# A change to a kernel

A Trainium2 kernel in raw Bass. Each change is traced through the code before it is run; then its result is given, and at the end why.

## The inputs

From the reference program:

~~~python
kernel_name = 'mk_xattn_ffn_d1_seqx_r4_5a5a89'
~~~

The reference program's inputs, by name, type and shape:

~~~text
x: float32 [4, 512, 256]
ctx_1024: float32 [4, 512, 256]
L0_xattn_Wq: float32 [256, 256]
L0_xattn_bq: float32 [256]
L0_xattn_Wk: float32 [256, 256]
L0_xattn_bk: float32 [256]
L0_xattn_Wv: float32 [256, 256]
L0_xattn_bv: float32 [256]
L0_xattn_Wo: float32 [256, 256]
L0_xattn_bo: float32 [256]
L0_ffn_w1: float32 [1024, 256]
L0_ffn_b1: float32 [1024]
L0_ffn_w2: float32 [256, 1024]
L0_ffn_b2: float32 [256]
~~~

## The kernel

This version passes the check below. Parts that the changes do not touch are left out, as marked.

~~~python
from contextlib import ExitStack
import concourse.bass as bass
from concourse import mybir
ALU = mybir.AluOpType
ACT = mybir.ActivationFunctionType
AX = mybir.AxisListType
F32 = mybir.dt.float32
F32R = mybir.dt.float32r
BF16 = mybir.dt.bfloat16
P = 128
B, S, D = 4, 512, 256
H, DH = 16, 16
F = 1024
REACH = 64
EPS = 1e-5
BIG = 3.0e38
C = D // P
TT = S // P
FC = F // P
QB = 32
NB = S // QB
WB = 2 * REACH // QB + 1
WIN = WB * QB
UNITS = 4
HU = H // UNITS
PER_BANK = 3
NWIN = UNITS * NB
STEPS = -(-NWIN // PER_BANK)
AHEAD = 3
RING = 6
TPAD = REACH // QB
TJ = NB + 2 * TPAD
SCALE = DH ** -0.5
C_IDENT, C_QUAD, C_HEAD, C_DELTA, C_EDGE = 0, 128, 256, 264, 296
C_END = C_EDGE + 2 * QB
def windows_of(t):
    return [(n // NB, n % NB, n - PER_BANK * t)
            for n in range(PER_BANK * t, min(PER_BANK * (t + 1), NWIN))]
def runs_of(t):
    out = []
    for u, j, slot in windows_of(t):
        if out and out[-1][0] == u:
            out[-1][2] += 1
        else:
            out.append([u, j, 1, slot])
    return out
def finished_blocks(t):
    out = []
    for u, j, n, _ in runs_of(t):
        before = max(0, j - TPAD)
        after = NB if j + n == NB else max(0, j + n - TPAD)
        if after > before:
            out.append((u, before, after))
    return out
def last_step(u):
    return (NB * (u + 1) - 1) // PER_BANK
class Banks:
    def __init__(self, names):
        self.place, self.uses = {}, [0] * 8
        for name, i in names:
            self.place[name] = (i, self.uses[i])
            self.uses[i] += 1
T1_AT = (12, 15)
HALF = S // 2
def bank_uses(prefetch, attention=True, weights=False):
    next_scores = [(("scores of next", t), t) for t in range(AHEAD)]
    if not attention:
        return Banks([(("k", 0), 3), (("k", 1), 4), (("v", 0), 5), (("v", 1), 0), (("norm1_t", 0), 1),
                      (("norm1_t", 1), 2), (("q", 0), 3), (("q", 1), 4)] + next_scores)
    names = []
    for t in range(AHEAD, STEPS):
        names.append((("scores", t), t % RING))
        for u in range(UNITS):
            if t - AHEAD - 1 == (NB * u) // PER_BANK:
                names.append((("context", u), 6 + u % 2))
        if prefetch and t in T1_AT:
# ... lines 77 to 86 left out
def hidden_pieces(last):
    if last:
        return [(n, n % FC, slice(HALF * (n // FC), HALF * (n // FC + 1))) for n in range(2 * FC)]
    return [(n, n, slice(0, S)) for n in range(FC)]
SECOND_AT = 2
DVE_OWN = 60
def xattn_ffn_kernel(nc, x, ctx_t, wq_t, wk_t, wv_t, wo_t, w1_t, w2_t, cols, rows, consts, out):
    START, FIRST = bank_uses(True, attention=False), bank_uses(True, weights=True)
    LOOP, LAST = bank_uses(True), bank_uses(False)
    with ExitStack() as ctx:
        def sb(name, shape, dt=F32):
            return ctx.enter_context(nc.sbuf_tensor(name, shape, dt))
        def sem(name):
            return ctx.enter_context(nc.semaphore(name))
        bank = [ctx.enter_context(nc.psum_tensor(f"bank{i}", [P, 512], F32)) for i in range(8)]
        wq = sb("wq", [P, C, D])
        wk = sb("wk", [P, C, D])
        wv = sb("wv", [P, C, D])
        wo = sb("wo", [P, C, D])
        raw = sb("raw", [P, 2 * C * F])
        w1 = raw[:, 0:C * F].rearrange("p (c n) -> p c n", c=C)
        w2 = raw[:, C * F:].rearrange("p (c n) -> p c n", c=FC)
        hid = raw[:, 0:3 * S].rearrange("p (i s) -> p i s", i=3)
        x1_b2 = raw[:, 3 * S:5 * S].rearrange("p (t d) -> p t d", t=TT)
        y = raw[:, 5 * S:7 * S].rearrange("p (t d) -> p t d", t=TT)
        w_hi = sb("w_hi", [P, 3, C, D], F32R)
        w_lo = sb("w_lo", [P, 3, C, D], F32R)
        sign1 = sb("sign1", [P, C, F], F32R)
        sign2 = sb("sign2", [P, FC, D], F32R)
        alpha1 = sb("alpha1", [P, FC])
        alpha2 = sb("alpha2", [P, D])
        col = sb("col", [P, 3 * C + FC])
        bo_row = sb("bo_row", [P, D])
# ... lines 120 to 124 left out
        ones = sb("ones", [P, P])
# ... lines 126 to 131 left out
        bq, bk, bv, b1 = col[:, 0:C], col[:, C:2 * C], col[:, 2 * C:3 * C], col[:, 3 * C:]
        x_in = sb("x_in", [P, TT, D])
        ctx_in = sb("ctx_in", [P, C, S])
        x_bo = sb("x_bo", [P, TT, D])
        stats1 = sb("stats1", [P, TT, 6])
        mv1 = sb("mv1", [P, TT, 2])
        rstd1 = sb("rstd1", [P, TT])
        norm1 = sb("norm1", [P, TT, D])
        norm1_t = sb("norm1_t", [P, C, S])
        q_t = sb("q_t", [P, C, S + 2 * REACH])
        k_t = sb("k_t", [P, C, S])
        v_t = sb("v_t", [P, C, S])
        k_diag = sb("k_diag", [P, UNITS, NB, P])
        v_ones = sb("v_ones", [P, UNITS, NB, P])
        part_max = sb("part_max", [P, 2, TJ, WB])
        neg_max = sb("neg_max", [P, 2, NB])
        max_diag = sb("max_diag", [P, 2, S + 2 * REACH], F32R)
        probs = sb("probs", [P, 3, PER_BANK, WIN])
        num = sb("num", [P, C, S])
        den = sb("den", [P, S])
        attn_t = sb("attn_t", [P, C, S])
        x1 = sb("x1", [P, TT, D])
        stats2 = sb("stats2", [P, TT, 6])
        mv2 = sb("mv2", [P, TT, 2])
        rstd2 = sb("rstd2", [P, TT])
        norm2 = sb("norm2", [P, TT, D])
        n2_hi = sb("n2_hi", [P, C, S], F32R)
        n2_lo = sb("n2_lo", [P, C, S], F32R)
        hid_hi = sb("hid_hi", [P, 3, S], F32R)
# ... lines 161 to 167 left out
        wo_loaded, w12_loaded = sem("wo_loaded"), sem("w12_loaded")
        rows_loaded = sem("rows_loaded")
# ... lines 170 to 174 left out
        filled = [sem(f"filled{i}") for i in range(8)]
        emptied = [sem(f"emptied{i}") for i in range(8)]
        dve_done, pool_done = sem("dve_done"), sem("pool_done")
        stats1_ready, rstd1_ready, norm1_ready = sem("stats1_ready"), sem("rstd1_ready"), sem("norm1_ready")
        norm1_hi_ready = sem("norm1_hi_ready")
        ctx_hi_ready, ctx_lo_ready = sem("ctx_hi_ready"), sem("ctx_lo_ready")
        w_hi_ready, w_lo_ready = sem("w_hi_ready"), sem("w_lo_ready")
        k_diag_dve, k_diag_pool, v_ready = sem("k_diag_dve"), sem("k_diag_pool"), sem("v_ready")
        x_bo_ready = sem("x_bo_ready")
        max_ready, shifted = sem("max_ready"), sem("shifted")
        half_read = sem("half_read")
        ctx_raw_ready, attn_ready = sem("ctx_raw_ready"), sem("attn_ready")
        x1_b2_ready = sem("x1_b2_ready")
        stats2_ready, rstd2_ready, norm2_ready = sem("stats2_ready"), sem("rstd2_ready"), sem("norm2_ready")
        n2_hi_ready = sem("n2_hi_ready")
        hid_hi_ready, hid_lo_ready = sem("hid_hi_ready"), sem("hid_lo_ready")
        y_ready = sem("y_ready")
        def part(tile_ap, offset, *dims):
            return bass.AP(tile_ap.tensor, tile_ap.offset + offset, [tile_ap.ap[0], *dims])
        def uses_before(plan, b, name):
# ... lines 195 to 206 left out
        def of_last_row(plan, b, name):
            i, _ = LOOP.place[name]
            assert FIRST.place[name] == LOOP.place[name] and FIRST.uses[i] == LOOP.uses[i]
            return LOOP, b - 1, name
        def wait_filled(eng, plan, b, name):
            i, before = uses_before(plan, b, name)
            eng.wait_ge(filled[i], before + 1)
            return i
        def wait_read(eng, plan, b, name):
            i, before = uses_before(plan, b, name)
            eng.wait_ge(emptied[i], before + 1)
        class Own:
            def __init__(self, eng, done):
                self.eng, self.done, self.base, self.n = eng, done, 0, 0
            def mark(self, ins):
                self.n += 1
                return ins.then_inc(self.done, 1)
            def wait(self):
                self.eng.wait_ge(self.done, self.base + self.n)
            def enter(self, base):
                self.base, self.n = base, 0
        def tokens(dram, offset):
            return bass.AP(dram.tensor, offset, [[D, P], [P * D, TT], [1, D]])
        def features(dram, offset):
            return bass.AP(dram.tensor, offset, [[S, P], [P * S, C], [1, S]])
        block = ctx.enter_context(nc.Block())
        @block.sync
        def _(sp):
            def load_weights(tile, dram, loaded):
                sp.dma_start(tile, dram.rearrange("(c p) n -> p c n", p=P)).then_inc(loaded, 16)
            sp.dma_start(ctx_in[:, :, :], features(ctx_t, 0)).then_inc(ctx_loaded, 16)
            sp.dma_start(x_in[:, :, :], tokens(x, 0)).then_inc(x_loaded, 16)
            load_weights(wv[:, :, :], wv_t, wv_loaded)
            load_weights(wq[:, :, :], wq_t, wq_loaded)
            sp.dma_start(bo_row[:, :], rows[0:1, :].partition_broadcast(P)).then_inc(rows_loaded, 16)
            sp.dma_start(b2_row[:, :], rows[1:2, :].partition_broadcast(P)).then_inc(rows_loaded, 16)
            load_weights(w1, w1_t, w12_loaded)
            load_weights(w2, w2_t, w12_loaded)
            load_weights(wo[:, :, :], wo_t, wo_loaded)
            def load_row(next_row, rows_done, projected):
                sp.wait_ge(x_bo_ready, rows_done)
                sp.wait_ge(norm1_ready, rows_done)
                sp.dma_start(x_in[:, :, :], tokens(x, next_row)).then_inc(x_loaded, 16)
                sp.wait_ge(v_ready, projected)
                sp.dma_start(ctx_in[:, :, :], features(ctx_t, next_row)).then_inc(ctx_loaded, 16)
# ... lines 252 to 262 left out
        def _(pool):
            own = Own(pool, pool_done)
            def rstd(stats_ready, made, ready, mv, dst, tiles):
                pool.wait_ge(stats_ready, made)
                own.mark(pool.tensor_tensor(dst[:, tiles], mv[:, tiles, 1], eps[:, tiles], ALU.add))
                own.wait()
                pool.tensor_tensor(dst[:, tiles], dst[:, tiles], minus_half[:, tiles],
                                   ALU.pow).then_inc(ready, 1)
            def add_row(dst, src, row, ready):
                pool.tensor_tensor(dst, src, part(row[:, :], 0, [0, TT], [1, D]), ALU.add).then_inc(ready, 1)
            def k_diag_odd(plan, b, m):
                wait_read(pool, plan, b, ("k", m))
                for p in range(HU):
                    dst = k_diag[:, 2 * m + 1, :, QB * p:QB * (p + 1)]
                    keys = k_t[:, m, :].rearrange("r (j k) -> r j k", k=QB)
                    mask = head_mask[:, 2 * p + 1:2 * p + 2]
                    if p == 0:
                        i = pool.tensor_tensor(dst, keys, part(mask, 0, [0, NB], [0, QB]), ALU.mult)
                    else:
                        i = pool.tensor_scalar(dst, keys, mask, 1.0, ALU.mult, ALU.mult)
                i.then_inc(k_diag_pool, 1)
            def fold_sizes(w, chunks, sized):
                pool.wait_ge(abs_ready, sized)
                while chunks > 1:
                    chunks //= 2
                    i = pool.tensor_tensor(w[:, 0:chunks, :], w[:, 0:chunks, :], w[:, chunks:2 * chunks, :],
                                           ALU.add)
                    if chunks > 1:
                        own.mark(i)
                        own.wait()
                i.then_inc(folded, 1)
            def add_bv(b, m, half):
                pool.wait_ge(ctx_raw_ready, 2 * C * b + (2 * m + half + 1))
                q = slice(HALF * half, HALF * (half + 1))
                pool.tensor_tensor(attn_t[:, m, q], num[:, m, q], part(bv[:, m:m + 1], 0, [0, HALF]),
                                   ALU.add).then_inc(attn_ready, 1)
            def iteration(plan, b):
                prefetch = plan is not LAST
                if prefetch:
                    rstd(stats1_ready, b + 2, rstd1_ready, mv1, rstd1, slice(0, TT))
                for m in range(C):
                    for half in range(2):
                        add_bv(b, m, half)
                    if plan is FIRST and m == 0:
                        fold_sizes(w1, C, 2)
                        fold_sizes(w2, FC, 4)
                for half in range(2):
                    rstd(stats2_ready, 2 * b + (half + 1), rstd2_ready, mv2, rstd2,
                         slice(TT // 2 * half, TT // 2 * (half + 1)))
                if prefetch:
                    k_diag_odd(plan, b, 0)
                wait_read(pool, plan, b, ("attn_out", TT - 1))
                if plan is FIRST:
                    wait_filled(pool, plan, b, "alpha2")
                add_row(x1_b2, x1[:, :, :], b2_row, x1_b2_ready)
                if prefetch:
                    k_diag_odd(plan, b, 1)
                    add_row(x_bo[:, :, :], x_in[:, :, :], bo_row, x_bo_ready)
            pool.memset(minus_half[:, :], -0.5)
            pool.memset(eps[:, :], EPS)
            pool.memset(ones[:, :], 1.0).then_inc(ones_ready, 1)
            pool.memset(v_ones[:, 0:UNITS // 2, :, :], 0.0).then_inc(zeros_ready, 1)
            pool.wait_ge(ones_ready, 1)
            rstd(stats1_ready, 1, rstd1_ready, mv1, rstd1, slice(0, TT))
            pool.memset(v_ones[:, UNITS // 2:, :, :], 0.0).then_inc(zeros_ready, 1)
            pool.wait_ge(const_loaded, 32)
            for m in range(C):
                k_diag_odd(START, 0, m)
            pool.wait_ge(rows_loaded, 32)
            add_row(x_bo[:, :, :], x_in[:, :, :], bo_row, x_bo_ready)
            iteration(FIRST, 0)
            before = own.n
            with pool.Fori(1, B - 1) as b:
                own.enter((b - 1) * 3 + before)
                iteration(LOOP, b)
# ... lines 338 to 341 left out
        def _(act):
            def copy_norm1_t(plan, b, c):
                i = wait_filled(act, plan, b, ("norm1_t", c))
                act.activation(norm1_t[:, c, :], bank[i][:, :], ACT.Identity).then_inc(emptied[i], 1)
            def upper_norm1(plan, b, c):
                i = wait_filled(act, plan, b, ("norm1_t", c))
                act.activation(norm1_hi[:, c, :], bank[i][:, :], ACT.Identity).then_inc(norm1_hi_ready, 1)
            def upper_ctx(plan, b, c):
                if c == 0:
                    act.wait_ge(ctx_loaded, 16 * b + 32)
                    if plan is not FIRST:
                        for i in range(2):
                            wait_filled(act, *of_last_row(plan, b, ("ffn_out", i)))
                act.activation(ctx_hi[:, c, :], ctx_in[:, c, :], ACT.Identity).then_inc(ctx_hi_ready, 1)
            def project_bias(plan, b, kind, m):
                dst, bias = {"q": (q_dst, bq), "k": (k_dst, bk)}[kind]
                i = wait_filled(act, plan, b, (kind, m))
                act.activation(dst[m], bank[i][:, :], ACT.Identity, bias=bias[:, m:m + 1]).then_inc(emptied[i], 1)
            q_dst = [q_t[:, m, REACH:REACH + S] for m in range(C)]
            k_dst = [k_t[:, m, :] for m in range(C)]
            def exp_step(plan, b, t):
                act.wait_ge(shifted, b * STEPS + (t + 1))
                i, _ = uses_before(plan, b, ("scores", t))
                w = WIN * len(windows_of(t))
                act.activation(probs[:, t % 3, :, :].rearrange("p a b -> p (a b)")[:, 0:w],
                               bank[i][:, 0:w], ACT.Exp, scale=SCALE).then_inc(emptied[i], 1)
            def num_den(plan, b, u, half):
                m, r = u // 2, 64 * (u % 2)
                q = slice(HALF * half, HALF * (half + 1))
                i = wait_filled(act, plan, b, ("context", u))
                if u == 2:
                    act.wait_ge(ctx_raw_ready, 2 * C * b + (half + 1))
                act.activation(num[r:r + 64, m, q], bank[i][r:r + 64, q], ACT.Identity)
                act.activation(den[r:r + 64, q], bank[i][64 - r:128 - r, q],
                               ACT.Identity).then_inc(emptied[i] if half else half_read, 1)
            def upper_norm2(plan, b, half):
                q = slice(HALF * half, HALF * (half + 1))
                for c in range(C):
                    i = wait_filled(act, plan, b, ("norm2_t", C * half + c))
                    act.activation(n2_hi[:, c, q], bank[i][:, 0:HALF], ACT.Identity).then_inc(n2_hi_ready, 1)
            def sign_or_size(n, size):
                if n == 0:
                    act.wait_ge(w12_loaded, 32)
                w = raw[:, C * F // 2 * n:C * F // 2 * (n + 1)]
                sign = (sign1, sign2)[n // 2][:, :, :].rearrange("p a b -> p (a b)")
                if size:
                    act.wait_ge(signs_ready, n + 1)
                    act.activation(w, w, ACT.Abs).then_inc(abs_ready, 1)
                else:
                    act.activation(sign[:, C * F // 2 * (n % 2):C * F // 2 * (n % 2 + 1)], w,
                                   ACT.Sign).then_inc(signs_ready, 1)
            def iteration(plan, b):
                prefetch = plan is not LAST
                for t in range(STEPS + 2):
                    if prefetch and t + AHEAD in T1_AT:
                        upper_norm1(plan, b, T1_AT.index(t + AHEAD))
                    if prefetch and t == STEPS - 3:
                        project_bias(plan, b, "k", 0)
                    if t < STEPS:
                        exp_step(plan, b, t)
                    for u in range(UNITS):
                        if t == last_step(u) + 2:
                            num_den(plan, b, u, 0)
                            num_den(plan, b, u, 1)
                    if plan is FIRST and t in (3, 4, 5):
                        i = t - 3
                        act.activation(w_hi[:, i, :, :], (wq, wk, wv)[i][:, :, :],
                                       ACT.Identity).then_inc(w_hi_ready, 1)
                    if prefetch and t in (9, 10):
                        upper_ctx(plan, b, t - 9)
                    if plan is FIRST and 8 <= t < 16:
                        sign_or_size((t - 8) // 2, t % 2 == 1)
                    if plan is not FIRST and t == 6:
                        act.wait_ge(y_ready, b)
                        act.dma_start(tokens(out, (b - 1) * (S * D)), y[:, :, :]).then_inc(y_free, 16)
                if prefetch:
                    for m in range(C):
                        project_bias(plan, b, "q", m)
                    project_bias(plan, b, "k", 1)
                act.activation(wait_slot[:, 1:2], ones[:, 0:1], ACT.Gelu)
                upper_norm2(plan, b, 0)
                if prefetch:
                    upper_norm2(plan, b, 1)
                if plan is FIRST:
                    wait_read(act, plan, b, "alpha1")
                for n, i, q in hidden_pieces(plan is LAST):
                    if plan is LAST and n == SECOND_AT:
                        upper_norm2(plan, b, 1)
                    k, w = wait_filled(act, plan, b, ("hidden", n)), q.stop - q.start
                    act.activation(hid[:, n % 3, 0:w], bank[k][:, 0:w], ACT.Gelu, bias=b1[:, i:i + 1],
                                   scale=alpha1[:, i:i + 1]).then_inc(emptied[k], 1)
                    wait_read(act, plan, b, ("hidden", n))
                    act.activation(hid_hi[:, n % 3, 0:w], hid[:, n % 3, 0:w],
                                   ACT.Identity).then_inc(hid_hi_ready, 1)
            act.dma_start(wk[:, :, :], wk_t.rearrange("(c p) n -> p c n", p=P)).then_inc(wk_loaded, 16)
            act.dma_start(const[:, :], consts).then_inc(const_loaded, 16)
            act.dma_start(col[:, :], cols).then_inc(const_loaded, 16)
# ... lines 439 to 454 left out
        def _(dve):
            own = Own(dve, dve_done)
            def statistics(src, stats, mv, stats_ready, tiles):
                for t in tiles:
                    own.mark(dve.bn_stats(stats[:, t, :], src[:, t, :]))
                own.wait()
                dve.memset(wait_slot[:, 0:1], 0.0)
                for t in tiles:
                    i = dve.bn_aggr(mv[:, t, :], stats[:, t, :])
                i.then_inc(stats_ready, 1)
            def normalize(src, mv, rstd, dst, rstd_ready, made, ready, tiles):
                dve.wait_ge(rstd_ready, made)
                for t in tiles:
                    i = dve.tensor_scalar(dst[:, t, :], src[:, t, :], mv[:, t, 0:1], rstd[:, t:t + 1],
                                          ALU.subtract, ALU.mult)
                i.then_inc(ready, 1)
            def k_diag_even(plan, b, m, heads):
                wait_read(dve, plan, b, ("k", m))
                for p in heads:
                    i = dve.tensor_scalar(
                        k_diag[:, 2 * m, :, QB * p:QB * (p + 1)],
                        k_t[:, m, :].rearrange("r (j k) -> r j k", k=QB),
                        head_mask[:, 2 * p:2 * p + 1], None, ALU.mult)
                if HU - 1 in heads:
                    i.then_inc(k_diag_dve, 1)
            def v_transpose(plan, b, m):
                i = wait_filled(dve, plan, b, ("v", m))
                dve.transpose(v_t[:, m, :], bank[i][:, :]).then_inc(emptied[i], 1)
            def v_ones_set(m):
                dve.wait_ge(zeros_ready, m + 1)
                for u in (2 * m, 2 * m + 1):
                    dve.tensor_copy(part(v_ones[:, u, 0, 64 * (1 - u % 2):], 0, [P, NB], [DH, HU], [1, DH]),
                                    part(const[:, C_QUAD:], 0, [0, NB], [QB, HU], [0, DH]))
            def v_place(plan, b, m, heads):
                wait_read(dve, plan, b, ("v", m))
                for p in heads:
                    r = slice(QB * p, QB * (p + 1))
                    dst = v_ones[r, 2 * m, 0, DH * p:DH * (p + 1)]
                    i = dve.tensor_copy(
                        part(dst, 0, [NB * P + 64, 2], [P, NB], [1, DH]),
                        v_t[r, m, :].rearrange("k (j s d) -> k s j d", j=NB, s=2))
                if HU - 1 in heads:
                    i.then_inc(v_ready, 1)
            def step_max(plan, b, t, rows_on=0):
                i = wait_filled(dve, plan, b, (("scores", "scores of next")[rows_on], t))
                for u, j, n, slot in runs_of(t):
                    own.mark(dve.tensor_reduce(
                        part_max[:, u % 2, j + TPAD:j + TPAD + n, :].rearrange("p a b -> p (a b)"),
                        bank[i][:, WIN * slot:WIN * (slot + n)].rearrange("p (a b) -> p a b", b=QB),
                        AX.X, ALU.max, apply_transpose=True))
                own.wait()
                for u, i0, i1 in finished_blocks(t):
                    first = part_max[:, u % 2, i0, WB - 1:WB]
                    last = own.mark(dve.tensor_reduce(
                        neg_max[:, u % 2, i0:i1],
                        part(first, 0, [WB, i1 - i0], [WB - 1, WB]),
                        AX.X, ALU.max, negate=True))
                own.wait()
                for u, i0, i1 in finished_blocks(t):
                    n = i1 - i0
                    last = dve.tensor_tensor(
                        max_diag[:, u % 2, REACH + QB * i0:REACH + QB * i1].rearrange("p (a b) -> p a b", b=QB),
                        part(delta, 0, [0, n], [1, QB]),
                        part(neg_max[:, u % 2, i0:i1], 0, [1, n], [0, QB]), ALU.mult)
                last.then_inc(max_ready, 1)
            def reciprocal(q):
                own.mark(dve.reciprocal(den[:, q], den[:, q]))
            def divide(m, half):
                own.wait()
                q = slice(HALF * half, HALF * (half + 1))
                dve.tensor_tensor(num[:, m, q], num[:, m, q], den[:, q], ALU.mult).then_inc(ctx_raw_ready, 1)
            def wait_num_den(plan, b, m, half):
                if half:
                    wait_read(dve, plan, b, ("context", 2 * m))
                    wait_read(dve, plan, b, ("context", 2 * m + 1))
                else:
                    dve.wait_ge(half_read, UNITS * b + (2 * m + 2))
            def mean_size(plan, name, dst, count):
                i = wait_filled(dve, plan, 0, name)
                dve.tensor_scalar(dst[:, :], bank[i][:, 0:dst.shape[1]], 1.0 / count, None,
                                  ALU.mult).then_inc(emptied[i], 1)
            def residual(plan, b, i):
                k = wait_filled(dve, plan, b, ("attn_out", i))
                dve.tensor_tensor(x1[:, i, :], bank[k][:, 0:D], x_bo[:, i, :], ALU.add).then_inc(emptied[k], 1)
            def statistics2(plan, b, half):
                tiles = range(TT // 2 * half, TT // 2 * (half + 1))
                for i in tiles:
                    wait_read(dve, plan, b, ("attn_out", i))
                statistics(x1, stats2, mv2, stats2_ready, tiles)
            def lower_norm2(plan, b, half):
                q = slice(HALF * half, HALF * (half + 1))
                for c in range(C):
                    n = C * half + c
                    i, _ = uses_before(plan, b, ("norm2_t", n))
                    dve.wait_ge(n2_hi_ready, 2 * C * b + (n + 1))
                    dve.tensor_tensor(n2_lo[:, c, q], bank[i][:, 0:HALF], n2_hi[:, c, q].bitcast(F32),
                                      ALU.subtract).then_inc(emptied[i], 1)
            def scale_out(plan, b, i):
                k = wait_filled(dve, *of_last_row(plan, b, ("ffn_out", i)))
                dve.tensor_tensor(norm2[:, 2 * i:2 * i + 2, :], bank[k][:, :].rearrange("p (t d) -> p t d", d=D),
                                  part(alpha2[:, :], 0, [0, 2], [1, D]), ALU.mult).then_inc(emptied[k], 1)
            def finish_row(plan, b):
                for i in range(2):
                    wait_read(dve, *of_last_row(plan, b, ("ffn_out", i)))
                dve.wait_ge(x1_b2_ready, b)
                dve.wait_ge(y_free, 16 * b)
                dve.tensor_tensor(y[:, :, :], norm2[:, :, :], x1_b2[:, :, :], ALU.add).then_inc(y_ready, 1)
            def finish_half(i):
                t = slice(2 * i, 2 * i + 2)
                wait_read(dve, *of_last_row(LAST, B, ("ffn_out", i)))
                dve.wait_ge(x1_b2_ready, B)
                dve.wait_ge(y_free, 16 * B)
                dve.tensor_tensor(y[:, t, :], norm2[:, t, :], x1_b2[:, t, :], ALU.add).then_inc(y_ready, 1)
            def iteration(plan, b):
# ... lines 569 to 573 left out
                for t in range(AHEAD, STEPS):
# ... lines 575 to 582 left out
                    if prefetch and t in T1_AT:
# ... lines 584 to 586 left out
                        dve.tensor_tensor(norm1_lo[:, c, :], bank[i][:, :], norm1_hi[:, c, :].bitcast(F32),
                                          ALU.subtract).then_inc(emptied[i], 1)
                    if prefetch and t in (14, 15):
                        c = t - 14
                        dve.wait_ge(ctx_hi_ready, C * b + (c + 1))
                        dve.tensor_tensor(ctx_lo[:, c, :], ctx_in[:, c, :], ctx_hi[:, c, :].bitcast(F32),
                                          ALU.subtract).then_inc(ctx_lo_ready, 1)
                    if plan is FIRST and t in (17, 18, 19):
                        i = t - 17
                        dve.wait_ge(w_hi_ready, i + 1)
                        dve.tensor_tensor(w_lo[:, i, :, :], (wq, wk, wv)[i][:, :, :],
                                          w_hi[:, i, :, :].bitcast(F32), ALU.subtract).then_inc(w_lo_ready, 1)
                    if plan is FIRST and t in (4, 5):
                        k_diag_even(START, 0, 1, range(2 * t - 8, 2 * t - 6))
                    if plan is FIRST and t == 6:
                        v_ones_set(1)
                    if plan is FIRST and t == 7:
# ... lines 604 to 607 left out
                                if piece == 0:
                                    wait_num_den(plan, b, 0, half)
                                q0 = HALF * half + HALF // 2 * piece
                                reciprocal(slice(q0, q0 + HALF // 2))
                                if piece == 1:
                                    divide(0, half)
                if prefetch:
                    k_diag_even(plan, b, 0, range(HU))
                for half in range(2):
                    wait_num_den(plan, b, 1, half)
                    reciprocal(slice(HALF * half, HALF * (half + 1)))
                    divide(1, half)
                dve.wait_ge(x_bo_ready, b + 1)
                halves = (range(TT // 2), range(TT // 2, TT))
                if plan is FIRST:
                    mean_size(plan, "alpha1", alpha1, D)
                for i in halves[0]:
                    residual(plan, b, i)
                statistics2(plan, b, 0)
# ... lines 627 to 676 left out
            normalize(x_in, mv1, rstd1, norm1, rstd1_ready, 1, norm1_ready, range(TT))
            k_diag_even(START, 0, 0, range(HU))
            v_transpose(START, 0, 0)
            v_ones_set(0)
            v_transpose(START, 0, 1)
            v_place(START, 0, 0, range(HU))
            for t in range(AHEAD):
                step_max(START, -1, t, 1)
            iteration(FIRST, 0)
            before = own.n
            with dve.Fori(1, B - 1) as b:
                own.enter((b - 1) * DVE_OWN + before)
                iteration(LOOP, b)
                assert own.n == DVE_OWN, own.n
            own.enter((B - 2) * DVE_OWN + before)
            iteration(LAST, B - 1)
        @block.tensor
        def _(pe):
            def take(plan, b, name):
                i, before = uses_before(plan, b, name)
                if not (isinstance(before, int) and before == 0):
                    pe.wait_ge(emptied[i], before)
                return i
            def keep_busy(n):
                for _ in range(n):
                    pe.matmul(bank[2][:, 0:P], ones[:, :], ones[:, :], start=True, stop=True)
            def transpose_norm(plan, b, name, src, c, tiles):
                i = take(plan, b, name)
                for k, t in enumerate(tiles):
                    ins = pe.transpose(bank[i][:, P * k:P * (k + 1)], src[:, t, P * c:P * (c + 1)], ident)
                ins.then_inc(filled[i], 1)
            def transpose_norm2(plan, b, half):
                pe.wait_ge(norm2_ready, 2 * b + (half + 1))
                for c in range(C):
                    transpose_norm(plan, b, ("norm2_t", C * half + c), norm2, c,
                                   range(TT // 2 * half, TT // 2 * (half + 1)))
            def project(plan, b, kind, m):
                i = take(plan, b, (kind, m))
                half = slice(P * m, P * (m + 1))
                if plan is START:
                    w, src = {"q": (wq, norm1_t), "k": (wk, ctx_in), "v": (wv, ctx_in)}[kind]
                    passes = [(w[:, c, half], src[:, c, :]) for c in range(C)]
                else:
                    n = ("q", "k", "v").index(kind)
                    hi, lo = (norm1_hi, norm1_lo) if kind == "q" else (ctx_hi, ctx_lo)
                    passes = [(w[:, n, c, half], src[:, c, :]) for c in range(C)
                              for w, src in ((w_hi, hi), (w_lo, hi), (w_hi, lo))]
                for k, (w, src) in enumerate(passes):
                    ins = pe.matmul(bank[i][:, :], w, src, start=(k == 0), stop=(k == len(passes) - 1))
                ins.then_inc(filled[i], 1)
            def scores(plan, b, t, rows_on=0):
                i = take(plan, b, (("scores", "scores of next")[rows_on], t))
                b = b + rows_on
                n = len(windows_of(t))
                pe.matmul(part(bank[i][:, 0:1], 0, [WIN, n], [WIN - QB, 2], [1, QB]), ident16[:, :],
                          part(edge16[:, 0, 0:1], 0, [0, n], [QB, 2], [1, QB]),
                          start=True, stop=False, skip_group_check=True)
                for u, j, slot in windows_of(t):
                    if j == 0 and u % 2 == 0:
                        pe.wait_ge(k_diag_dve, C * b + (u // 2 + 1))
                    if j == 0 and u % 2 == 1:
                        pe.wait_ge(k_diag_pool, C * b + (u // 2 + 1))
                    w0 = 1 if j < TPAD else 0
                    w1_ = WB - 1 if j >= NB - TPAD else WB
                    ins = pe.matmul(bank[i][:, WIN * slot + QB * w0:WIN * slot + QB * w1_],
                                    k_diag[:, u, j, :], q_t[:, u // 2, QB * (j + w0):QB * (j + w1_)],
                                    start=False, stop=False, skip_group_check=True)
                ins.then_inc(filled[i], 1)
            def shift(plan, b, t):
                i, _ = uses_before(plan, b, ("scores", t))
                u, j, _ = windows_of(t)[-1]
                last = NB * u + min(j + 2 * TPAD, NB - 1)
                pe.wait_ge(max_ready, b * STEPS + (last // PER_BANK + 1))
                for u, j, n, slot in runs_of(t):
                    ins = pe.matmul(bank[i][:, WIN * slot:WIN * (slot + n)], quad_ones[:, :],
                                    part(max_diag[:, u % 2, QB * j:QB * j + 1], 0, [QB, n], [1, WIN]),
                                    start=False, stop=True, skip_group_check=True)
                ins.then_inc(shifted, 1)
            def context(plan, b, t):
                wait_read(pe, plan, b, ("scores", t))
                for u, j, slot in windows_of(t):
# ... lines 758 to 765 left out
                                    start=(j == 0), stop=(j == NB - 1), skip_group_check=True)
                    if j == NB - 1:
                        ins.then_inc(filled[i], 1)
            def attention_out(plan, b, i):
                pe.wait_ge(attn_ready, 2 * C * b + (2 * C - 1 + i // (TT // 2)))
                k = take(plan, b, ("attn_out", i))
                for m in range(C):
                    ins = pe.matmul(bank[k][:, 0:D], attn_t[:, m, P * i:P * (i + 1)], wo[:, m, :],
                                    start=(m == 0), stop=(m == C - 1))
                ins.then_inc(filled[k], 1)
            def sums_of_sizes(plan, which):
                k = take(plan, 0, which)
                if which == "alpha1":
                    pe.wait_ge(folded, 1)
                    for i in range(FC):
                        ins = pe.matmul(bank[k][:, i:i + 1], w1[:, 0, P * i:P * (i + 1)], ones[:, 0:1],
                                        start=True, stop=True)
                else:
                    pe.wait_ge(folded, 2)
                    ins = pe.matmul(bank[k][:, 0:D], ones[:, :], w2[:, 0, :], start=True, stop=True)
                ins.then_inc(filled[k], 1)
            def hidden(plan, b, n, i, q):
                k, w = take(plan, b, ("hidden", n)), q.stop - q.start
# ... lines 789 to 800 left out
            def ffn_out(plan, b, n, i, q):
                for half_ in (hid_hi, hid_lo):
                    pe.wait_ge(hid_hi_ready if half_ is hid_hi else hid_lo_ready, b * FC + (n + 1))
                    for t in range(q.start // P, q.stop // P):
# ... lines 805 to 811 left out
                        if i == FC - 1 and t % 2 and half_ is hid_lo:
                            ins.then_inc(filled[k], 1)
            def iteration(plan, b):
                prefetch = plan is not LAST
                for t in range(AHEAD, STEPS):
                    scores(plan, b, t)
                    if prefetch and t in T1_AT:
                        if t == T1_AT[0]:
                            pe.wait_ge(norm1_ready, b + 2)
                        transpose_norm(plan, b, ("norm1_t", T1_AT.index(t)), norm1, T1_AT.index(t), range(TT))
                    if prefetch and t == STEPS - 1:
                        if plan is FIRST:
                            pe.wait_ge(w_lo_ready, 3)
                        pe.wait_ge(ctx_lo_ready, C * b + C)
                        project(plan, b, "k", 0)
                    if t > AHEAD:
                        context(plan, b, t - AHEAD - 1)
                    shift(plan, b, t - AHEAD)
                shift(plan, b, STEPS - 3)
                shift(plan, b, STEPS - 2)
                context(plan, b, STEPS - 4)
                shift(plan, b, STEPS - 1)
                for t in range(STEPS - 3, STEPS):
                    context(plan, b, t)
                if prefetch:
                    for c in range(C):
                        wait_read(pe, plan, b, ("norm1_t", c))
                    for m in range(C):
                        project(plan, b, "q", m)
                    project(plan, b, "k", 1)
                else:
                    keep_busy(14)
                if plan is FIRST:
                    sums_of_sizes(plan, "alpha1")
                    pe.wait_ge(wo_loaded, 16)
                attention_out(plan, b, 0)
                attention_out(plan, b, 1)
                if prefetch:
                    project(plan, b, "v", 0)
                attention_out(plan, b, 2)
                attention_out(plan, b, 3)
                if prefetch:
                    project(plan, b, "v", 1)
                    scores(plan, b, 0, 1)
                else:
                    keep_busy(8)
                if plan is FIRST:
                    sums_of_sizes(plan, "alpha2")
                transpose_norm2(plan, b, 0)
                if prefetch:
                    for t in range(1, AHEAD):
                        scores(plan, b, t, 1)
                    transpose_norm2(plan, b, 1)
                pieces = hidden_pieces(plan is LAST)
                for k in range(len(pieces) + 2):
                    if plan is LAST and k == SECOND_AT:
                        transpose_norm2(plan, b, 1)
                    if k < len(pieces):
                        hidden(plan, b, *pieces[k])
                    if k >= 2:
                        ffn_out(plan, b, *pieces[k - 2])
# ... lines 873 to 885 left out
            for c in range(C):
                wait_read(pe, START, 0, ("norm1_t", c))
            pe.wait_ge(wq_loaded, 16)
            for m in range(C):
                project(START, 0, "q", m)
            wait_read(pe, START, 0, ("q", 0))
            pe.wait_ge(tables_ready, 1)
            for t in range(AHEAD):
                scores(START, -1, t, 1)
            wait_read(pe, START, 0, ("q", 1))
            iteration(FIRST, 0)
            with pe.Fori(1, B - 1) as b:
                iteration(LOOP, b)
            iteration(LAST, B - 1)
def kernel(x, ctx_1024, L0_xattn_Wq, L0_xattn_bq, L0_xattn_Wk, L0_xattn_bk, L0_xattn_Wv, L0_xattn_bv,
           L0_xattn_Wo, L0_xattn_bo, L0_ffn_w1, L0_ffn_b1, L0_ffn_w2, L0_ffn_b2):
    import numpy as np
    import concourse.bacc as bacc
    from concourse.bass_utils import run_bass_kernel_spmd
    def t(a):
        return np.ascontiguousarray(np.asarray(a).T)
    def by_unit(a):
        a = np.asarray(a)
        shape = a.shape
        return np.ascontiguousarray(a.reshape(C, HU, 2, DH, -1).transpose(0, 2, 1, 3, 4).reshape(shape))
    def columns(a):
        return np.asarray(a).reshape(-1, P).T
# ... lines 913 to 930 left out
    args = [nc.dram_tensor(name, a.shape, mybir.dt.from_np(a.dtype), kind="ExternalInput").ap()
            for name, a in arrays.items()]
    out = nc.dram_tensor("y_out", (B, S, D), F32, kind="ExternalOutput").ap()
# ... lines 934 to 937 left out
~~~

## The check

Each version is built for the chip and then run in the instruction-level simulator with its race detector on. The run must end, and the outputs must be finite and agree with the reference within bounds. A version can fail by a data race, a semaphore race, a deadlock, NaN or inf, wrong values, a read of memory that it has not written, or a refusal by the build. The simulator fills memory that was never written with NaN and refuses most reads of bytes that still belong to an earlier tile. The race detector takes semaphore waits and drains, with what follows from them, as order. Queue order serves between TensorE's matmuls and transposes, except in the row-tile case below; on another engine it does not order a compute instruction's write after an earlier compute instruction's read, whatever the distance. It also counts as data races, when nothing orders them, two engines on one PSUM bank and 32-partition quadrant, reads included; two matmuls from different row tiles of one tiling mode into one bank and quadrant; and two Pool instructions in which different Q7 cores both read or both write the same 16 partitions, the cores being counted from each operand's start partition. A wait on an engine's compute instruction covers its earlier compute instructions. Most reads of SBUF or PSUM bytes last written under another tensor's name are refused, padding included.

## Change 1, to the kernel above

~~~diff
--- before.py
+++ after.py
@@ -66,7 +66,7 @@
     next_scores = [(("scores of next", t), t) for t in range(AHEAD)]
     if not attention:
         return Banks([(("k", 0), 3), (("k", 1), 4), (("v", 0), 5), (("v", 1), 0), (("norm1_t", 0), 1),
-                      (("norm1_t", 1), 2), (("q", 0), 3), (("q", 1), 4)] + next_scores)
+                      (("norm1_t", 1), 2), (("q", 0), 3), (("q", 1), 4), ("bias_out", 7)] + next_scores)
     names = []
     for t in range(AHEAD, STEPS):
         names.append((("scores", t), t % RING))
@@ -109,8 +109,8 @@
         hid = raw[:, 0:3 * S].rearrange("p (i s) -> p i s", i=3)
         x1_b2 = raw[:, 3 * S:5 * S].rearrange("p (t d) -> p t d", t=TT)
         y = raw[:, 5 * S:7 * S].rearrange("p (t d) -> p t d", t=TT)
-        w_hi = sb("w_hi", [P, 3, C, D], F32R)
-        w_lo = sb("w_lo", [P, 3, C, D], F32R)
+        w_hi = sb("w_hi", [P, 4, C, D], F32R)
+        w_lo = sb("w_lo", [P, 4, C, D], F32R)
         sign1 = sb("sign1", [P, C, F], F32R)
         sign2 = sb("sign2", [P, FC, D], F32R)
         alpha1 = sb("alpha1", [P, FC])
@@ -137,10 +137,8 @@
         mv1 = sb("mv1", [P, TT, 2])
         rstd1 = sb("rstd1", [P, TT])
         norm1 = sb("norm1", [P, TT, D])
-        norm1_t = sb("norm1_t", [P, C, S])
         q_t = sb("q_t", [P, C, S + 2 * REACH])
         k_t = sb("k_t", [P, C, S])
-        v_t = sb("v_t", [P, C, S])
         k_diag = sb("k_diag", [P, UNITS, NB, P])
         v_ones = sb("v_ones", [P, UNITS, NB, P])
         part_max = sb("part_max", [P, 2, TJ, WB])
@@ -149,8 +147,11 @@
         probs = sb("probs", [P, 3, PER_BANK, WIN])
         num = sb("num", [P, C, S])
         den = sb("den", [P, S])
-        attn_t = sb("attn_t", [P, C, S])
+        v_t = num
+        attn_hi = sb("attn_hi", [P, C, S], F32R)
+        attn_lo = sb("attn_lo", [P, C, S], F32R)
         x1 = sb("x1", [P, TT, D])
+        norm1_t = x1[:, :, :].rearrange("p t d -> p (t d)").rearrange("p (c s) -> p c s", c=C)
         stats2 = sb("stats2", [P, TT, 6])
         mv2 = sb("mv2", [P, TT, 2])
         rstd2 = sb("rstd2", [P, TT])
@@ -179,11 +180,12 @@
         norm1_hi_ready = sem("norm1_hi_ready")
         ctx_hi_ready, ctx_lo_ready = sem("ctx_hi_ready"), sem("ctx_lo_ready")
         w_hi_ready, w_lo_ready = sem("w_hi_ready"), sem("w_lo_ready")
+        bv_wo_ready, bias_ready = sem("bv_wo_ready"), sem("bias_ready")
         k_diag_dve, k_diag_pool, v_ready = sem("k_diag_dve"), sem("k_diag_pool"), sem("v_ready")
         x_bo_ready = sem("x_bo_ready")
         max_ready, shifted = sem("max_ready"), sem("shifted")
         half_read = sem("half_read")
-        ctx_raw_ready, attn_ready = sem("ctx_raw_ready"), sem("attn_ready")
+        ctx_raw_ready, attn_hi_ready, attn_ready = sem("ctx_raw_ready"), sem("attn_hi_ready"), sem("attn_ready")
         x1_b2_ready = sem("x1_b2_ready")
         stats2_ready, rstd2_ready, norm2_ready = sem("stats2_ready"), sem("rstd2_ready"), sem("norm2_ready")
         n2_hi_ready = sem("n2_hi_ready")
@@ -240,9 +242,9 @@
             load_weights(wq[:, :, :], wq_t, wq_loaded)
             sp.dma_start(bo_row[:, :], rows[0:1, :].partition_broadcast(P)).then_inc(rows_loaded, 16)
             sp.dma_start(b2_row[:, :], rows[1:2, :].partition_broadcast(P)).then_inc(rows_loaded, 16)
+            load_weights(wo[:, :, :], wo_t, wo_loaded)
             load_weights(w1, w1_t, w12_loaded)
             load_weights(w2, w2_t, w12_loaded)
-            load_weights(wo[:, :, :], wo_t, wo_loaded)
             def load_row(next_row, rows_done, projected):
                 sp.wait_ge(x_bo_ready, rows_done)
                 sp.wait_ge(norm1_ready, rows_done)
@@ -291,21 +293,13 @@
                         own.mark(i)
                         own.wait()
                 i.then_inc(folded, 1)
-            def add_bv(b, m, half):
-                pool.wait_ge(ctx_raw_ready, 2 * C * b + (2 * m + half + 1))
-                q = slice(HALF * half, HALF * (half + 1))
-                pool.tensor_tensor(attn_t[:, m, q], num[:, m, q], part(bv[:, m:m + 1], 0, [0, HALF]),
-                                   ALU.add).then_inc(attn_ready, 1)
             def iteration(plan, b):
                 prefetch = plan is not LAST
                 if prefetch:
                     rstd(stats1_ready, b + 2, rstd1_ready, mv1, rstd1, slice(0, TT))
-                for m in range(C):
-                    for half in range(2):
-                        add_bv(b, m, half)
-                    if plan is FIRST and m == 0:
-                        fold_sizes(w1, C, 2)
-                        fold_sizes(w2, FC, 4)
+                if plan is FIRST:
+                    fold_sizes(w1, C, 2)
+                    fold_sizes(w2, FC, 4)
                 for half in range(2):
                     rstd(stats2_ready, 2 * b + (half + 1), rstd2_ready, mv2, rstd2,
                          slice(TT // 2 * half, TT // 2 * (half + 1)))
@@ -328,7 +322,7 @@
             pool.wait_ge(const_loaded, 32)
             for m in range(C):
                 k_diag_odd(START, 0, m)
-            pool.wait_ge(rows_loaded, 32)
+            pool.wait_ge(bias_ready, 1)
             add_row(x_bo[:, :, :], x_in[:, :, :], bo_row, x_bo_ready)
             iteration(FIRST, 0)
             before = own.n
@@ -374,6 +368,10 @@
                 act.activation(num[r:r + 64, m, q], bank[i][r:r + 64, q], ACT.Identity)
                 act.activation(den[r:r + 64, q], bank[i][64 - r:128 - r, q],
                                ACT.Identity).then_inc(emptied[i] if half else half_read, 1)
+            def upper_attn(b, m, half):
+                act.wait_ge(ctx_raw_ready, 2 * C * b + (2 * m + half + 1))
+                q = slice(HALF * half, HALF * (half + 1))
+                act.activation(attn_hi[:, m, q], num[:, m, q], ACT.Identity).then_inc(attn_hi_ready, 1)
             def upper_norm2(plan, b, half):
                 q = slice(HALF * half, HALF * (half + 1))
                 for c in range(C):
@@ -403,10 +401,14 @@
                         if t == last_step(u) + 2:
                             num_den(plan, b, u, 0)
                             num_den(plan, b, u, 1)
-                    if plan is FIRST and t in (3, 4, 5):
+                    if plan is FIRST and 3 <= t < 7:
                         i = t - 3
-                        act.activation(w_hi[:, i, :, :], (wq, wk, wv)[i][:, :, :],
+                        if i == 3:
+                            act.wait_ge(wo_loaded, 16)
+                        act.activation(w_hi[:, i, :, :], (wq, wk, wv, wo)[i][:, :, :],
                                        ACT.Identity).then_inc(w_hi_ready, 1)
+                    if t in (17, 18):
+                        upper_attn(b, 0, t - 17)
                     if prefetch and t in (9, 10):
                         upper_ctx(plan, b, t - 9)
                     if plan is FIRST and 8 <= t < 16:
@@ -415,9 +417,12 @@
                         act.wait_ge(y_ready, b)
                         act.dma_start(tokens(out, (b - 1) * (S * D)), y[:, :, :]).then_inc(y_free, 16)
                 if prefetch:
-                    for m in range(C):
-                        project_bias(plan, b, "q", m)
+                    project_bias(plan, b, "q", 0)
+                upper_attn(b, 1, 0)
+                if prefetch:
+                    project_bias(plan, b, "q", 1)
                     project_bias(plan, b, "k", 1)
+                upper_attn(b, 1, 1)
                 act.activation(wait_slot[:, 1:2], ones[:, 0:1], ACT.Gelu)
                 upper_norm2(plan, b, 0)
                 if prefetch:
@@ -523,6 +528,11 @@
                 own.wait()
                 q = slice(HALF * half, HALF * (half + 1))
                 dve.tensor_tensor(num[:, m, q], num[:, m, q], den[:, q], ALU.mult).then_inc(ctx_raw_ready, 1)
+            def lower_attn(b, m, half):
+                dve.wait_ge(attn_hi_ready, 2 * C * b + (2 * m + half + 1))
+                q = slice(HALF * half, HALF * (half + 1))
+                dve.tensor_tensor(attn_lo[:, m, q], num[:, m, q], attn_hi[:, m, q].bitcast(F32),
+                                  ALU.subtract).then_inc(attn_ready, 1)
             def wait_num_den(plan, b, m, half):
                 if half:
                     wait_read(dve, plan, b, ("context", 2 * m))
@@ -591,10 +601,10 @@
                         dve.wait_ge(ctx_hi_ready, C * b + (c + 1))
                         dve.tensor_tensor(ctx_lo[:, c, :], ctx_in[:, c, :], ctx_hi[:, c, :].bitcast(F32),
                                           ALU.subtract).then_inc(ctx_lo_ready, 1)
-                    if plan is FIRST and t in (17, 18, 19):
-                        i = t - 17
+                    if plan is FIRST and 16 <= t < 20:
+                        i = t - 16
                         dve.wait_ge(w_hi_ready, i + 1)
-                        dve.tensor_tensor(w_lo[:, i, :, :], (wq, wk, wv)[i][:, :, :],
+                        dve.tensor_tensor(w_lo[:, i, :, :], (wq, wk, wv, wo)[i][:, :, :],
                                           w_hi[:, i, :, :].bitcast(F32), ALU.subtract).then_inc(w_lo_ready, 1)
                     if plan is FIRST and t in (4, 5):
                         k_diag_even(START, 0, 1, range(2 * t - 8, 2 * t - 6))
@@ -611,12 +621,15 @@
                                 reciprocal(slice(q0, q0 + HALF // 2))
                                 if piece == 1:
                                     divide(0, half)
+                lower_attn(b, 0, 0)
+                lower_attn(b, 0, 1)
                 if prefetch:
                     k_diag_even(plan, b, 0, range(HU))
                 for half in range(2):
                     wait_num_den(plan, b, 1, half)
                     reciprocal(slice(HALF * half, HALF * (half + 1)))
                     divide(1, half)
+                    lower_attn(b, 1, half)
                 dve.wait_ge(x_bo_ready, b + 1)
                 halves = (range(TT // 2), range(TT // 2, TT))
                 if plan is FIRST:
@@ -680,8 +693,15 @@
             v_ones_set(0)
             v_transpose(START, 0, 1)
             v_place(START, 0, 0, range(HU))
+            dve.wait_ge(wo_loaded, 16)
+            for m in range(C):
+                i = dve.tensor_scalar(norm2[:, m, :], wo[:, m, :], bv[:, m:m + 1], None, ALU.mult)
+            i.then_inc(bv_wo_ready, 1)
             for t in range(AHEAD):
                 step_max(START, -1, t, 1)
+            i = wait_filled(dve, START, 0, "bias_out")
+            dve.wait_ge(rows_loaded, 32)
+            dve.tensor_tensor(bo_row[:, :], bank[i][:, 0:D], bo_row[:, :], ALU.add).then_inc(bias_ready, 1)
             iteration(FIRST, 0)
             before = own.n
             with dve.Fori(1, B - 1) as b:
@@ -769,9 +789,11 @@
             def attention_out(plan, b, i):
                 pe.wait_ge(attn_ready, 2 * C * b + (2 * C - 1 + i // (TT // 2)))
                 k = take(plan, b, ("attn_out", i))
+                parts = ((attn_hi, w_hi), (attn_lo, w_hi), (attn_hi, w_lo))
                 for m in range(C):
-                    ins = pe.matmul(bank[k][:, 0:D], attn_t[:, m, P * i:P * (i + 1)], wo[:, m, :],
-                                    start=(m == 0), stop=(m == C - 1))
+                    for n, (attn, w) in enumerate(parts):
+                        ins = pe.matmul(bank[k][:, 0:D], attn[:, m, P * i:P * (i + 1)], w[:, 3, m, :],
+                                        start=(m == 0 and n == 0), stop=(m == C - 1 and n == len(parts) - 1))
                 ins.then_inc(filled[k], 1)
             def sums_of_sizes(plan, which):
                 k = take(plan, 0, which)
@@ -821,7 +843,7 @@
                         transpose_norm(plan, b, ("norm1_t", T1_AT.index(t)), norm1, T1_AT.index(t), range(TT))
                     if prefetch and t == STEPS - 1:
                         if plan is FIRST:
-                            pe.wait_ge(w_lo_ready, 3)
+                            pe.wait_ge(w_lo_ready, 4)
                         pe.wait_ge(ctx_lo_ready, C * b + C)
                         project(plan, b, "k", 0)
                     if t > AHEAD:
@@ -843,7 +865,6 @@
                     keep_busy(14)
                 if plan is FIRST:
                     sums_of_sizes(plan, "alpha1")
-                    pe.wait_ge(wo_loaded, 16)
                 attention_out(plan, b, 0)
                 attention_out(plan, b, 1)
                 if prefetch:
@@ -893,6 +914,11 @@
             for t in range(AHEAD):
                 scores(START, -1, t, 1)
             wait_read(pe, START, 0, ("q", 1))
+            i = take(START, 0, "bias_out")
+            pe.wait_ge(bv_wo_ready, 1)
+            for m in range(C):
+                ins = pe.matmul(bank[i][:, 0:D], ones[:, :], norm2[:, m, :], start=(m == 0), stop=(m == C - 1))
+            ins.then_inc(filled[i], 1)
             iteration(FIRST, 0)
             with pe.Fori(1, B - 1) as b:
                 iteration(LOOP, b)
~~~

### Trace

1. The diff, in order.
 - `bank_uses`: START gains `("bias_out", 7)`, a use of PSUM bank 7.
 - `w_hi`, `w_lo` grow from 3 to 4 matrices; the tensors `norm1_t`, `v_t` and `attn_t` go.
 - `v_t = num`; `attn_hi` and `attn_lo` are new (F32R); `norm1_t` becomes a view of `x1`.
 - Semaphores `bv_wo_ready`, `bias_ready` and `attn_hi_ready` are new.
 - SP: the `wo` load moves ahead of `w1` and `w2`.
 - Pool: `add_bv` goes; `fold_sizes` runs earlier; the `rows_loaded` wait becomes `bias_ready >= 1`.
 - ACT: `upper_attn`; a fourth `w_hi` copy after `wo_loaded`; the q bias steps are interleaved.
 - DVE: `lower_attn`; a fourth `w_lo`; in START, `bv * wo` into `norm2`, then `bo_row` updated from bank 7.
 - PE: `attention_out` makes three passes; the `w_lo_ready` wait becomes 4; its `wo_loaded` wait goes; START gains the `bias_out` matmuls.

2. Space. Per partition, one matrix of [C, D] fp32 is 2048 bytes, so `w_hi` and `w_lo` add 4096. `attn_hi` plus `attn_lo` add 8192. The three removed tensors give back 3 * 4096 = 12288. Net growth is 0.

3. Does the view `norm1_t` clash with `x1`? The view covers 4*256 = 1024 = 2*512 elements. ACT writes it in START and PE reads it in `project(START, 0, "q", m)`. DVE first writes `x1` in `residual`, after `wait_filled` on `attn_out`, a PE event later than those projections. The name of the underlying tensor is `x1` throughout. Ordered.

4. Does `v_t = num` overwrite live data? Inside a row, the `("v", 0)` bank is filled after `attention_out(plan, b, 1)`, which waits `attn_ready >= 4b + 3`. That count covers both `lower_attn(b, 0, half)` and hence the ACT reads behind them, so a transpose that waits for `("v", 0)` may overwrite `num[:, 0]`. `("v", 1)` follows `attention_out` 2 and 3, with `attn_ready >= 4b + 4`, covering `num[:, 1]`. In the other direction, `num_den` waits for the context bank of unit u. The context matmul reads `v_ones` of u//2, made by `v_place` from `v_t[:, u//2]`; its `v_ready` wait lies in the omitted lines of `context`. Nothing printed contradicts the order.

5. `attn_hi` and `attn_lo` across rows. ACT rewrites `attn_hi` after `ctx_raw_ready`, incremented by a DVE `divide`. DVE had waited for the `attn_out` fills of the previous row in `residual`, so PE has finished reading. `attn_lo` is written by DVE under the same wait. The reads by `lower_attn` precede that later `divide` on DVE, whose completion covers them.

6. Could the new ACT waits cycle? With NWIN = 64, STEPS = 22 and `last_step` is 5, 10, 15, 21. At t = 17 ACT first runs `num_den(u=2)`, which already waits `ctx_raw_ready >= 4b + 1` and `4b + 2`; `upper_attn(b, 0, 0)` and `(b, 0, 1)` at t = 17 and 18 ask for the same values. For m = 1, `upper_attn(b, 1, 0)` waits 4b+3 from `divide(1, 0)`, and DVE's `lower_attn(1, 0)` comes after that divide. No cycle here.

7. Weights and operands. ACT copies `wo` at t = 6 after `wo_loaded >= 16`; DVE makes `w_lo` 3 at t = 19 after `w_hi_ready >= 4`; PE waits `w_lo_ready >= 4` before `project(..., "k", 0)`, ahead of `attention_out`. Both matmul operands are F32R. The three passes start once and stop once over 256 columns of one bank.

8. The START bias. `norm2[:, m, :] = wo * bv` and an all-ones stationary matrix give sum over p, m of bv*wo, the correct contribution because softmax rows sum to one. PE waits `bv_wo_ready`. `ones` is covered since DVE's `normalize` waited on a later Pool instruction. `norm2` is rewritten only after DVE waits for the `bias_out` fill. Pool's dropped `rows_loaded` wait follows through `bias_ready`, since DVE waits `rows_loaded >= 32` first.

9. Counting bank 7. START formerly had no use of bank 7; now `START.uses[7] = 1`. PE does `take(START, 0, "bias_out")` with before = 0, then `ins.then_inc(filled[i], 1)`, so `filled[7] = 1`. Who increments `emptied[7]` for this use? The only reader is `dve.tensor_tensor(bo_row[:, :], bank[i][:, 0:D], bo_row[:, :], ALU.add).then_inc(bias_ready, 1)`. Its one increment goes to `bias_ready`. Every comparable reader, such as `mean_size` or `residual`, increments `emptied`. So `emptied[7]` stays 0 while the plan has recorded one completed use.

10. Does a later wait include that use? The body of `uses_before` is partly omitted, but it must carry START's uses into FIRST: `filled[3]` already stands at 2 after START's k and q, and `wait_filled` for FIRST's scores on bank 3 would otherwise pass before they are written. Hence for FIRST's first bank-7 use, before is 1. `("context", 1)` sits on bank 6 + 1 = 7. In `take`, before is 1, not 0, so a PE take issues `pe.wait_ge(emptied[7], 1)`, with 0 available and the next increment coming only from `num_den` of that very context, after PE fills it.

11. Could omitted code in `context` skip that take? The printed `wait_num_den` still calls `wait_read(dve, plan, b, ("context", 2 * m + 1))` for half 1. For `("context", 1)` that requires `emptied[7] >= 2`, while `num_den(u=1)` brings it only to 1. The next increments on bank 7 need progress behind this DVE wait: `num_den(u=2)` half 1 needs `ctx_raw_ready >= 2`, which `divide(0, 1)` on DVE would give. Unit 3's context comes later still. ACT, DVE and then PE stop either way.

12. Weighing. The buffer aliases and new waits hold on the printed lines. The missing `emptied[7]` increment leaves the bank count short by one on every schedule, and the first row's context of unit 1 cannot get past it. The forecast is a deadlock in row 0.

Verdict before the run: it deadlocks (chance of passing: 4 in 100).

### Result

The version deadlocked.

~~~text
DeadlockException: Deadlock detected!
simulate(): machine quiescent with 41 timeline(s) still parked — deadlock:
  core 0 I-125: parked on SemWait { wait: SyncWait { sync_type: semaphore, id: 114, ant_name: Some("abs_ready"), wait_mode: sem_ge_imm, wait_value: Some(2), wait_reg: None }, receive_overhead_ns: 35 }
  core 0 I-2062: parked on SemWait { wait: SyncWait { sync_type: semaphore, id: 131, ant_name: Some("emptied7"), wait_mode: sem_ge_imm, wait_value: Some(1), wait_reg: None }, receive_overhead_ns: 12 }
  core 0 I-262: parked on SemWait { wait: SyncWait { sync_type: semaphore, id: 149, ant_name: Some("shifted"), wait_mode: sem_ge_imm, wait_value: Some(7), wait_reg: None }, receive_overhead_ns: 8 }
[cut]
~~~

## Trying a fix

Steps 9 and 10 found this. I-2062 parked on `emptied7` >= 1 fits PE's take for `("context", 1)`; ACT's `shifted` >= 7 and Pool's `abs_ready` >= 2 are downstream. The repair must count the DVE read of `bias_out` in `emptied[7]`, which Pool can also await.

~~~diff
--- before.py
+++ after.py
@@ -181,5 +181,5 @@
         ctx_hi_ready, ctx_lo_ready = sem("ctx_hi_ready"), sem("ctx_lo_ready")
         w_hi_ready, w_lo_ready = sem("w_hi_ready"), sem("w_lo_ready")
-        bv_wo_ready, bias_ready = sem("bv_wo_ready"), sem("bias_ready")
+        bv_wo_ready = sem("bv_wo_ready")
         k_diag_dve, k_diag_pool, v_ready = sem("k_diag_dve"), sem("k_diag_pool"), sem("v_ready")
         x_bo_ready = sem("x_bo_ready")
@@ -323,5 +323,5 @@
             for m in range(C):
                 k_diag_odd(START, 0, m)
-            pool.wait_ge(bias_ready, 1)
+            wait_read(pool, START, 0, "bias_out")
             add_row(x_bo[:, :, :], x_in[:, :, :], bo_row, x_bo_ready)
             iteration(FIRST, 0)
@@ -702,5 +702,5 @@
             i = wait_filled(dve, START, 0, "bias_out")
             dve.wait_ge(rows_loaded, 32)
-            dve.tensor_tensor(bo_row[:, :], bank[i][:, 0:D], bo_row[:, :], ALU.add).then_inc(bias_ready, 1)
+            dve.tensor_tensor(bo_row[:, :], bank[i][:, 0:D], bo_row[:, :], ALU.add).then_inc(emptied[i], 1)
             iteration(FIRST, 0)
             before = own.n
~~~

The DVE add brings `emptied[7]` to 1, so PE may fill the context of unit 1 and `num_den` then makes it 2. Pool waits for the same first count, and that next increment follows PE's wait on it, so no semaphore race should arise. The left-out body of `uses_before` and the aliases `v_t = num` and `norm1_t` on `x1`, not yet exercised beyond row 0's first steps, are the remaining risks; the printed orders favour a pass. Chance of passing: 82 in 100.

The patched version passed the check.

The run confirms that the count for bank 7 was the fault and that no second one lay behind it in the checker; the patched version was not run on a chip. The patch cures the fault: every printed change is kept except the name `bias_ready`, and Pool's wait still follows the DVE add, so no overlap is given up. That PE's `take` orders the next increment rests on left-out lines of `context`. Every other planned bank use whose last reader is printed has its `emptied` increment; earlier readers, such as `step_max`, need none.

## Why change 1 failed

The rule comes from the kernel's own bookkeeping: each planned use of a bank needs one `emptied` increment, made once its last reader is done, because later waits are counted from the plan. Before the change START used no bank 7, so the count before `("context", 1)` was 0 and `take` issued no wait there. On a chip the same semaphore would never reach 1, so the run would hang (not run).

The trace in hindsight. The forecast was right. Steps 9 and 10 decided it, and both hold.

Step 10 rested on the left-out lines of `uses_before` and `context`. It supported the carried count with `filled[3]` standing at 2 after START's k and q, and the wait in the message agrees with it. Step 11 supposed that `context` skips the take. The run parked on the wait for a count of 1, so its further stall at 2 was not reached. Its closing sentence is false in saying "either way": with the take in place PE stops first, and ACT stops behind it at `shifted` >= 7.

Step 4 left one order, `v_ready` inside `context`, to omitted lines. The patched version keeps the buffer aliases and the new ACT and DVE waits, so the doubts in steps 3 to 8 are settled for the checker.

To carry over. When a change adds a use to a bank plan whose waits are counted from that plan, check that the new use brings exactly one increment of that bank's `emptied` semaphore, ordered after its last reader, and find the next user of the bank.
